# Three stacked attention layers with layer norm, projections and a gate

A Trainium2 kernel in raw Bass, and a series of changes to it. Each change is traced through the code, then its result is given.

The first attention runs over T = 16 context tiles; `schedule` gives act, DVE, pool and the PE a `first`, a `stage` for each of t = 0 to 14 (twelve of them inside a `Fori` of two trips) and a `last`. For each tile act copies `raw` into `x_hi`, and pool (DVE for tile 0) subtracts to get the remainder `x_lo`. From these the PE makes eight projections into `ps` banks 0 and 1, then 16 score groups into banks 2 and 3, and `attend` accumulates into banks 4 to 7. Act evacuates keys, values and scores and takes the exponentials, while DVE and pool do the maxima, sums and normalisation in a ring of six score slots. Every cross-engine order is a counted semaphore, such as `kv_psum` and `kv_evac` for projections, `s_psum` and `s_evac` for scores, and `ctx_hi` and `ctx_lo` for the split context.

## The inputs

The reference program's inputs, by name, type and shape:

~~~text
x: float32 [4, 128, 512]
ctx_1024: float32 [4, 2048, 512]
L0_xattn_Wq: float32 [512, 512]
L0_xattn_bq: float32 [512]
L0_xattn_Wk: float32 [512, 512]
L0_xattn_bk: float32 [512]
L0_xattn_Wv: float32 [512, 512]
L0_xattn_bv: float32 [512]
L0_xattn_Wo: float32 [512, 512]
L0_xattn_bo: float32 [512]
L0_attn_Wq: float32 [512, 512]
L0_attn_Wk: float32 [512, 512]
L0_attn_Wv: float32 [512, 512]
L0_attn_Eq: float32 [129, 32]
L0_attn_Ek: float32 [129, 32]
L0_attn_Ev: float32 [129, 32]
L0_ffn_Wq: float32 [512, 512]
L0_ffn_bq: float32 [512]
L0_ffn_Wk: float32 [512, 512]
L0_ffn_bk: float32 [512]
L0_ffn_Wv: float32 [512, 512]
L0_ffn_bv: float32 [512]
L0_ffn_Wp: float32 [512, 512]
L0_ffn_bp: float32 [512]
L0_ffn_Wr: float32 [15, 512]
L0_ffn_br: float32 [15]
L0_ffn_Ws: float32 [2, 512]
L0_ffn_bs: float32 [2]
L0_ffn_temperature: float32 [16, 1, 1]
L0_ffn_query_embedding: float32 [16, 1, 32]
~~~

## The kernel

This version passes the check below. Parts that the changes do not touch are left out, as marked.

~~~python
from contextlib import ExitStack
import concourse.bass as bass
import numpy as np
from concourse import mybir
F32 = mybir.dt.float32
F32R = mybir.dt.float32r
BF16 = mybir.dt.bfloat16
ACT = mybir.ActivationFunctionType
ALU = mybir.AluOpType
AX = mybir.AxisListType
P = 128
B = 4
D = 512
C = D // P
H = 16
HD = D // H
J = P // HD
G = B * C
SK = 2048
T = SK // P
NR = 15
NG = NR + 2
EPS = 1e-5
SCALE = float(HD) ** -0.5
def program(nc, a, out):
    with ExitStack() as ctx:
        def sb(name, shape, dt=F32):
            return ctx.enter_context(nc.sbuf_tensor(name, shape, dt))
        def sem(name):
            return ctx.enter_context(nc.semaphore(name))
# ... lines 31 to 70 left out
        ps = ctx.enter_context(nc.psum_tensor("ps", [P, 8, 512], F32))
        def half(n, lo, hi):
            return s_buf[:, n, lo:hi, :].rearrange("p (c a) q -> p c (a q)", a=4)
        def as_bf16(t, n):
            return t.rearrange("p a q -> p (a q)").bitcast(BF16)[:, 0:n]
        RING = 6
        groups = s_buf[:, :, :, :].rearrange("p n h q -> p (n h) q")
        EXP_ORDER = (1, 0, 2, 3)
        def scores(k, b):
            n = (B * k + b) % RING
            return groups[:, n * H:(n + 1) * H, :]
# ... lines 82 to 121 left out
        def schedule(eng, first, stage, last):
            first()
            stage(0, 0)
            with eng.Fori(0, (T - 4) // 6) as i:
                for u in range(1, 7):
                    stage(6 * i + u, u % 6)
            stage(T - 3, (T - 3) % 6)
            stage(T - 2, (T - 2) % 6)
            last()
        WEIGHTS = [("Wo1", "kv_psum", 8 * T), ("Wq2", "kv_psum", 8 * T), ("Wk2", "wo_psum", B), ("Wv2", "q2_psum", C),
                   ("Wq3", "k2_psum", C), ("Wk3", "v2_psum", B), ("Wv3", "q3_psum", B), ("Wp3", "k3_psum", C)]
        @block.sync
        def _(sp):
            def load(dst, src, name):
                sp.dma_start(dst, src).then_inc(s[name], 16)
# ... lines 137 to 148 left out
            def ctx_load(t):
                sp.wait_ge(s["ctx_hi"], C * t)
                sp.wait_ge(s["ctx_lo"], C * t)
                load(raw[:], a["ctxT"][t], "ctx_in")
            ctx_load(1)
# ... lines 154 to 156 left out
            def group(dst, r, part, landed):
                for j in range(J):
                    load(dst[r * HD:(r + 1) * HD, j * 2048:(j + 1) * 2048],
                         part[j * HD:(j + 1) * HD].rearrange("p c n -> p (c n)"), landed)
            def k_pack1(n):
                if not (isinstance(n, int) and n == 1):
                    sp.wait_ge(s["s_psum"], 16 * n - 16)
                sp.wait_ge(s["k1_high"], C * n)
                group(k1_pack, 0, k1_parts[0], "k1_pack_in")
                group(k1_pack, 3, k1_parts[0], "k1_pack_in")
                sp.wait_ge(s["k1_mid"], C * n)
                group(k1_pack, 1, k1_parts[1], "k1_pack_in")
                sp.wait_ge(s["k1_low"], C * n)
                group(k1_pack, 2, k1_parts[2], "k1_pack_in")
# ... lines 171 to 188 left out
            def weight_load(n):
                if n == 0:
                    sp.wait_ge(s["ctx_hi"], C * T)
                    sp.wait_ge(s["ctx_lo"], C * T)
                else:
                    sp.wait_ge(s["wsplit_lo"], n)
                load(raw[:], a[WEIGHTS[n][0]], "wraw_in")
            def pack(dst, parts, done, landed):
                sp.wait_ge(s[done], C)
                for r in range(3):
                    for j in range(J):
                        load(dst[r * HD:(r + 1) * HD, j * 2048:(j + 1) * 2048],
                             parts[j * HD:(j + 1) * HD, r].rearrange("p c n -> p (c n)"), landed)
# ... lines 202 to 218 left out
        def _(pe):
            mm = nc.tensor.matmul
            PARTS = ((0, 0), (0, 1), (1, 0))
            x_parts, w_parts = (x_hi, x_lo), (w_hi, w_lo)
            def transposes(y, banks, k):
                for c in range(C):
                    for b in range(B):
                        if c == 0:
                            pe.wait_ge(s["ln_done"], B * k + b + 1)
                        last = nc.tensor.transpose(ps[:, banks + c, b * P:(b + 1) * P], y[:, b, c * P:(c + 1) * P], ident[:])
                    last.then_inc(s["tr_done"], 1)
            def proj_t(slot, bank, done, hg, low_ready=None):
                for n, (u, v) in enumerate(PARTS):
                    if n == 2 and low_ready is not None:
                        pe.wait_ge(s["ctx_lo"], low_ready)
                    for c in range(C):
                        last = mm(ps[:, bank, :], w_parts[v][:, slot, c, hg * P:(hg + 1) * P], x_parts[u][:, c, :],
                                  start=n + c == 0, stop=n == 2 and c == C - 1)
                last.then_inc(done, 1)
            def proj_n(slot, bank, done, b):
                for n, (u, v) in enumerate(PARTS):
                    for c in range(C):
                        last = mm(ps[:, bank, :], x_parts[u][:, c, b * P:(b + 1) * P], w_parts[v][:, slot, c, :],
                                  start=n + c == 0, stop=n == 2 and c == C - 1)
                last.then_inc(done, 1)
            def out_proj(slot, bank, done, b):
                for n, (u, v) in enumerate(PARTS):
                    for c in range(C):
                        last = mm(ps[:, bank, :], x_parts[u][:, b, c * P:(c + 1) * P], w_parts[v][:, slot, c, :],
                                  start=n + c == 0, stop=n == 2 and c == C - 1)
                last.then_inc(done, 1)
            def weight_ready(n):
                pe.wait_ge(s["wsplit_lo"], n + 1)
            def project(t, which):
                for n in which:
                    if n == 0:
                        pe.wait_ge(s["ctx_hi"], C * t + C)
                    if n >= 2 or not (isinstance(t, int) and t == 0):
                        pe.wait_ge(s["kv_evac"], 8 * t + n - 1)
                    if isinstance(t, int) and t == 0 and n % 4 == 0:
                        pe.wait_ge(s["wkv_lo"], 1 + n // 4)
                    if n < 4:
                        proj_t(0, n % 2, s["kv_psum"], n, low_ready=C * t + C if n == 0 else None)
                    else:
                        proj_n(1, n % 2, s["kv_psum"], n - 4)
            def score(t, b, chunks=range(C)):
                for hg in chunks:
                    g = b * C + hg
                    if g == 0:
                        pe.wait_ge(s["k1_pack_in"], 256 * t + 256)
                    if g >= 2 or not (isinstance(t, int) and t == 0):
                        pe.wait_ge(s["s_evac"], 16 * t + g - 1)
                    for j in range(J):
                        n = ((j * C + hg) * B + b) * P
                        dst = ps[:, 2 + g % 2, j * P:(j + 1) * P]
                        mm(dst, k1_pack[:, n:n + P], q1_pack_a[:, n:n + P], start=True, stop=False,
                           skip_group_check=True)
                        last = mm(dst, k1_pack[0:3 * HD, n:n + P], q1_pack_b[:, n:n + P], start=False, stop=True,
                                  skip_group_check=True)
                    last.then_inc(s["s_psum"], 1)
            def attend(t, k, b, first=False, final=False):
                pe.wait_ge(s["v_ready"], B * t + b + 1)
                if b < 3:
                    pe.wait_ge(s["attn_dve"], 3 * t + b + 1)
                else:
                    pe.wait_ge(s["attn_pool"], t + 1)
                for hg in range(C):
                    for j in range(J):
                        h = hg * J + j
                        last = mm(ps[j * HD:(j + 1) * HD, 4 + b, hg * P:(hg + 1) * P],
                                  v_buf[:, k % 2, b, h * HD:(h + 1) * HD], scores(k, b)[:, h, :],
                                  start=first and hg == 0, stop=final and hg == C - 1, skip_group_check=True)
                last.then_inc(s["av_done"], 1)
            def first():
                pe.wait_ge(s["ident_done"], 2)
                transposes(y_ln0, 4, 0)
                pe.wait_ge(s["wq_in"], 16)
                pe.wait_ge(s["x_hi_done"], C)
                for hg in range(C):
                    for c in range(C):
                        last = mm(ps[:, 4 + hg, :], wq_raw[:, c, hg * P:(hg + 1) * P], x_t0[:, c, :],
                                  start=c == 0, stop=c == C - 1)
                    last.then_inc(s["q_psum"], 1)
                project(0, range(8))
                pe.wait_ge(s["q1_pack_in"], 16 * 28)
                score(0, 0)
                project(1, range(4))
                for b in range(1, B):
                    score(0, b)
            def stage(t, k):
                zero = isinstance(t, int) and t == 0
                more = not (isinstance(t, int) and t == T - 2)
                project(t + 1, range(4, 8))
                for n in range(4):
                    score(t + 1, n // 2, (2 * (n % 2), 2 * (n % 2) + 1))
                    if more:
                        project(t + 2, (n,))
                attend(t, k, 0, first=zero)
                score(t + 1, 2)
                attend(t, k, 1, first=zero)
                score(t + 1, 3)
                attend(t, k, 2, first=zero)
                attend(t, k, 3, first=zero)
            def last():
                for b in range(B):
                    attend(T - 1, (T - 1) % 6, b, final=True)
            schedule(pe, first, stage, last)
            weight_ready(0)
            for b in range(B):
                pe.wait_ge(s["x_lo_done"], b + 1)
                out_proj(0, b, s["wo_psum"], b)
            transposes(y_ln, 4, 1)
# ... lines 331 to 342 left out
            def relative(parts, pack, psum_done, drained):
                for n in range(16):
                    drained(n)
                    for i in range(8):
                        r = 8 * n + i
                        rows = pack[0:3 * HD, :].rearrange("p (n q) -> p n q", q=P)[:, :, r]
                        for u in range(3):
                            last = mm(ps[:, n % 8, i * 64:(i + 1) * 64], parts[:, u, P - 1 - r:2 * P - 1 - r], rows,
                                      start=u == 0, stop=u == 2, skip_group_check=True)
                    last.then_inc(psum_done, 1)
            def rk_free(n):
                if n < 4:
                    pe.wait_ge(s["v2_evac"], n + 1)
                elif n < 8:
                    pe.wait_ge(s["kf_evac"], n - 3)
                else:
                    pe.wait_ge(s["rk_evac"], n - 7)
            def rq_free(n):
                if n < 8:
                    pe.wait_ge(s["rk_evac"], 8 + n + 1)
                else:
                    pe.wait_ge(s["rq_evac"], n - 7)
# ... lines 365 to 370 left out
            def logits(b):
                for hg in range(C):
                    g = b * C + hg
                    if g < 4:
                        pe.wait_ge(s["rq_evac"], 8 + g + 1)
                    else:
                        pe.wait_ge(s["lg_done"], g - 3)
                    for j in range(J):
                        mm(ps[:, hg, j * P:(j + 1) * P], s_buf[:, 1, (j * C + hg) * B + b, :], ident[:],
                           start=j == 0, stop=False, is_transpose=True, skip_group_check=True)
                    mm(ps[:, hg, :], k_t[:, hg, b * P:(b + 1) * P], blocks[:, g].rearrange("p j m -> p (j m)"),
                       start=False, stop=True, skip_group_check=True).then_inc(s["lg_psum"], 1)
            def attention_t(b):
                pe.wait_ge(s["exp2"], b + 1)
                for hg in range(C):
                    g = b * C + hg
                    if g < 4:
                        pe.wait_ge(s["rq_evac"], 12 + g + 1)
                    else:
                        pe.wait_ge(s["at_done"], g - 3)
                    for j in range(J):
                        last = nc.tensor.transpose(ps[:, 4 + hg, j * P:(j + 1) * P], lg[:, j * C + hg, b, :], ident[:])
                    last.then_inc(s["at_psum"], 1)
# ... lines 394 to 440 left out
            def logits3(b):
                bank = 4 * (b % 2)
                if b == 0:
                    pe.wait_ge(s["v3_done"], B)
                    pe.wait_ge(s["q3t_evac"], C)
                if b >= 2:
                    pe.wait_ge(s["sub3"], b - 1)
                for hg in range(C):
                    mm(ps[:, bank + hg, :], s_buf[:, 1, 32 + 4 * hg + b, :],
                       blocks[:, b * C + hg].rearrange("p j m -> p (j m)"), start=True, stop=True).then_inc(s["lg3_psum"], 1)
            def attention3_t(b):
                pe.wait_ge(s["exp3"], b + 1)
                if b < 2:
                    pe.wait_ge(s["sub3"], b + 3)
                else:
                    pe.wait_ge(s["at3_done"], C * (b - 1))
                for hg in range(C):
                    g = b * C + hg
                    for j in range(J):
                        last = nc.tensor.transpose(ps[:, 4 * (b % 2) + hg, j * P:(j + 1) * P], s_buf[:, 0, g * J + j, :],
                                                   ident[:])
                    last.then_inc(s["at3_psum"], 1)
# ... lines 463 to 486 left out
                last.then_inc(s["g_psum"], 1)
            weight_ready(7)
            for b in range(B):
                pe.wait_ge(s["ot3_lo"], b + 1)
                out_proj(1, b, s["y_psum"], b)
        @block.scalar
        def _(act):
            copy = nc.scalar.copy
            def ln_std(k):
                act.wait_ge(s["var_done"], k + 1)
                nc.scalar.activation(rstd[:], rstd[:], ACT.Sqrt).then_inc(s["std_done"], 1)
            def weight_hi(n):
                act.wait_ge(s["wraw_in"], 16 * (n + 1))
                act.wait_ge(s[WEIGHTS[n][1]], WEIGHTS[n][2])
                copy(w_hi[:, n % 2], raw[:]).then_inc(s["wsplit_hi"], 1)
            def ctx_split(t, b):
                if b == 0:
                    act.wait_ge(s["ctx_in"], 16 * t + 16)
                if not (isinstance(t, int) and t == 0):
                    act.wait_ge(s["kv_psum"], 8 * t - 3 + b)
                rows = slice(b * P, (b + 1) * P)
                copy(x_hi[:, :, rows], raw[:, :, rows]).then_inc(s["ctx_hi"], 1)
            def kv_copy(t, p, n):
                act.wait_ge(s["kv_psum"], 8 * t + n + 1)
                if n < 4:
                    if not (isinstance(t, int) and t == 0):
                        act.wait_ge(s["k1_low"], C * t)
                    nc.scalar.activation(k_t[:, n, :], ps[:, n % 2, :], ACT.Identity,
                                         bias=cols[:, 1, n:n + 1]).then_inc(s["kv_evac"], 1)
                else:
                    if not (isinstance(t, int) and t <= 1):
                        act.wait_ge(s["av_done"], 4 * (t - 1))
                    copy(v_buf[:, p, n - 4, :], ps[:, n % 2, :]).then_inc(s["kv_evac"], 1)
            def k_high(t, n):
                act.wait_ge(s["kv_evac"], 8 * t + n + 1)
                if n == 0 and not (isinstance(t, int) and t == 0):
                    act.wait_ge(s["k1_pack_in"], 256 * t)
                copy(k1_high[:, n, :], k_t[:, n, :]).then_inc(s["k1_high"], 1)
            def k_mid(t, n):
                act.wait_ge(s["k1_rest"], C * t + n + 1)
                copy(k1_parts[1][:, n, :], k_t[:, n, :]).then_inc(s["k1_mid"], 1)
            def s_copy(t, k, b, chunks=range(C)):
                for hg in chunks:
                    g = b * C + hg
                    if hg == 0 and not (isinstance(t, int) and B * t + b < RING):
                        act.wait_ge(s["av_done"], B * t + b + 1 - RING)
                    act.wait_ge(s["s_psum"], 16 * t + g + 1)
                    copy(scores(k, b)[:, hg * J:(hg + 1) * J, :], ps[:, 2 + g % 2, :]).then_inc(s["s_evac"], 1)
            def exp(t, k, b):
                act.wait_ge(s["sub_done"], 4 * t + EXP_ORDER.index(b) + 1)
                part = scores(k, b)
                nc.scalar.activation(part, part, ACT.Exp).then_inc(s["exp_done"], 1)
            def first():
                ln_std(0)
                for c in range(C):
                    act.wait_ge(s["tr_done"], c + 1)
                    copy(x_t0[:, c, :], ps[:, 4 + c, :]).then_inc(s["x_hi_done"], 1)
                act.wait_ge(s["wk_in"], 16)
                copy(w_hi[:, 0], wk_raw).then_inc(s["wkv_hi"], 1)
                for b in range(B):
                    ctx_split(0, b)
                act.wait_ge(s["wv_in"], 16)
                copy(w_hi[:, 1], wv_raw).then_inc(s["wkv_hi"], 1)
                act.wait_ge(s["bq_done"], 1)
                act.wait_ge(s["wkv_lo"], 2)
                for hg in range(C):
                    act.wait_ge(s["q_psum"], hg + 1)
                    nc.scalar.activation(q1_float[:, hg, :], ps[:, 4 + hg, :], ACT.Identity,
                                         bias=bq_scaled[:, hg:hg + 1], scale=SCALE).then_inc(s["q1_float"], 1)
                    act.wait_ge(s["q1_float"], hg + 1)
                    copy(q1_parts[0][:, hg, :], q1_float[:, hg, :]).then_inc(s["q1_high"], 1)
                for hg in range(C):
                    act.wait_ge(s["q1_rest"], hg + 1)
                    copy(q1_parts[1][:, hg, :], q1_float[:, hg, :]).then_inc(s["q1_mid"], 1)
                act.wait_ge(s["cols_in"], 16)
                act.wait_ge(s["tab_l"], 2)
                act.wait_ge(s["ln_done"], B)
                for n in range(8):
                    kv_copy(0, 0, n)
                    if n < C:
                        k_high(0, n)
                    if 1 <= n <= C:
                        k_mid(0, n - 1)
                for b in range(B):
                    ctx_split(1, b)
                s_copy(0, 0, 0)
                for n in range(C):
                    kv_copy(1, 1, n)
                    k_high(1, n)
                s_copy(0, 0, 1)
                k_mid(1, 0)
                k_mid(1, 1)
                s_copy(0, 0, 2)
                k_mid(1, 2)
                s_copy(0, 0, 3)
                k_mid(1, 3)
            def stage(t, k):
                more = not (isinstance(t, int) and t == T - 2)
                k1 = (k + 1) % 6
                for b in range(B):
                    kv_copy(t + 1, k1 % 2, C + b)
                    if more:
                        ctx_split(t + 2, b)
                    if b < 3:
                        exp(t, k, EXP_ORDER[b])
                if isinstance(t, int) and t == 0:
                    act.wait_ge(s["pos_done"], 1)
                s_copy(t + 1, k1, 0, (0, 1))
                exp(t, k, EXP_ORDER[3])
                for n in range(C):
                    if more:
                        kv_copy(t + 2, k % 2, n)
                    if n < 3:
                        s_copy(t + 1, k1, (n + 1) // 2, (2, 3) if n % 2 == 0 else (0, 1))
                    if more:
                        k_high(t + 2, n)
                if more:
                    k_mid(t + 2, 0)
                    k_mid(t + 2, 1)
                s_copy(t + 1, k1, 2)
                if more:
                    k_mid(t + 2, 2)
                s_copy(t + 1, k1, 3)
                if more:
                    k_mid(t + 2, 3)
            def last():
                weight_hi(0)
                for b in EXP_ORDER:
                    exp(T - 1, (T - 1) % 6, b)
            schedule(act, first, stage, last)
            def split_hi(c, bank):
                copy(x_hi[:, c, :], ps[:, bank, :]).then_inc(s["x_hi_done"], 1)
            for b in range(B):
                act.wait_ge(s["av_done"], B * (T - 1) + b + 1)
# ... lines 621 to 631 left out
            for hg in range(C):
                act.wait_ge(s["q2_psum"], hg + 1)
                copy(k_t[:, hg, :], ps[:, hg, :]).then_inc(s["q2_evac"], 1)
                act.wait_ge(s["q2_evac"], hg + 1)
                copy(q_parts[:, 0, hg, :], k_t[:, hg, :]).then_inc(s["qh"], 1)
            for hg in range(C):
                act.wait_ge(s["qr"], hg + 1)
                copy(q_parts[:, 1, hg, :], q_rest[:, hg, :]).then_inc(s["qm"], 1)
            weight_hi(3)
            kf = v_buf[:, 0]
            for hg in range(C):
                act.wait_ge(s["k2_psum"], hg + 1)
                copy(kf[:, hg, :], ps[:, 4 + hg, :]).then_inc(s["kf_evac"], 1)
                act.wait_ge(s["kf_evac"], hg + 1)
                copy(k_parts[:, 0, hg, :], kf[:, hg, :]).then_inc(s["kh"], 1)
            for hg in range(C):
                act.wait_ge(s["kr"], hg + 1)
                copy(k_parts[:, 1, hg, :], kf[:, hg, :]).then_inc(s["km"], 1)
            weight_hi(4)
            for b in range(B):
                act.wait_ge(s["v2_psum"], b + 1)
                copy(v_buf[:, 1, b, :], ps[:, b, :]).then_inc(s["v2_evac"], 1)
            weight_hi(5)
            for n in range(16):
# ... lines 656 to 658 left out
            def exp2(b):
                act.wait_ge(s["sub2"], b + 1)
                part = lg[:, :, b, :]
                nc.scalar.activation(part, part, ACT.Exp, scale=SCALE).then_inc(s["exp2"], 1)
            def at_copy(b):
                for hg in range(C):
                    act.wait_ge(s["at_psum"], C * b + hg + 1)
                    copy(probs_t[:, C * b + hg, :, :], ps[:, 4 + hg, :]).then_inc(s["at_done"], 1)
            exp2(0)
            exp2(1)
# ... lines 669 to 675 left out
            for b in range(B):
                act.wait_ge(s["av2"], b + 1)
                copy(k_t[:, b, :], ps[:, b, :]).then_inc(s["ot2_evac"], 1)
            ln_std(2)
            for c in range(C):
# ... lines 681 to 687 left out
            for hg in range(C):
                act.wait_ge(s["k3_psum"], hg + 1)
                for j in range(J // 2, J):
                    rows = slice(j * HD, (j + 1) * HD)
                    nc.scalar.activation(blocks[rows, hg::C, j, :], ps[rows, 4 + hg, :].rearrange("p (b q) -> p b q", b=B),
                                         ACT.Identity, bias=cols[rows, 2, hg:hg + 1]).then_inc(s["k3_blocks_act"], 1)
            weight_hi(7)
            act.wait_ge(s["q3t_psum"], 1)
            for c in range(C):
                copy(s_buf[:, 1, 32 + 4 * c:36 + 4 * c, :], ps[:, 4 + c, :]).then_inc(s["q3t_evac"], 1)
            def exp3(b):
                act.wait_ge(s["sub3"], b + 1)
                part = s_buf[:, 0, b * H:(b + 1) * H, :]
                nc.scalar.activation(part, part, ACT.Exp, scale=SCALE).then_inc(s["exp3"], 1)
            def at3_copy(b):
                for hg in range(C):
                    act.wait_ge(s["at3_psum"], C * b + hg + 1)
                    copy(probs_t[:, C * b + hg, :, :], ps[:, 4 * (b % 2) + hg, :]).then_inc(s["at3_done"], 1)
            exp3(0)
            exp3(1)
# ... lines 708 to 713 left out
            for b in range(B):
                act.wait_ge(s["av3"], b + 1)
                copy(k_t[:, b, :], ps[:, b, :]).then_inc(s["ot3_evac"], 1)
            for b in range(B):
                act.wait_ge(s["ot3_done"], b + 1)
                copy(x_hi[:, b, :], k_t[:, b, :]).then_inc(s["ot3_hi"], 1)
            act.wait_ge(s["g_sub"], 2)
            nc.scalar.activation(gate[:], gate[:], ACT.Exp).then_inc(s["g_exp"], 1)
        @block.gpsimd
        def _(pool):
# ... lines 724 to 728 left out
            for n, parts in enumerate((ek_parts, eq_parts)):
# ... lines 730 to 732 left out
                pool.wait_ge(s["tab_h"], n + 1)
                pool.tensor_tensor(t, t, u, ALU.subtract).then_inc(s["tab_r"], 1)
                pool.wait_ge(s["tab_r"], n + 1)
                pool.tensor_copy(v, t).then_inc(s["tab_m"], 1)
                pool.wait_ge(s["tab_m"], n + 1)
                pool.tensor_tensor(w, t, v, ALU.subtract).then_inc(s["tab_l"], 1)
            pool.wait_ge(s["bv_in"], 16)
            def k_rest(t, n):
                pool.wait_ge(s["k1_high"], C * t + n + 1)
                pool.tensor_tensor(k_t[:, n, :], k_t[:, n, :], k1_high[:, n, :], ALU.subtract).then_inc(s["k1_rest"], 1)
            def k_low(t, n):
                pool.wait_ge(s["k1_mid"], C * t + n + 1)
                pool.tensor_tensor(k1_parts[2][:, n, :], k_t[:, n, :], k1_parts[1][:, n, :],
                                   ALU.subtract).then_inc(s["k1_low"], 1)
            def v_bias(t, p):
                for b in range(B):
                    pool.wait_ge(s["kv_evac"], 8 * t + 4 + b + 1)
                    pool.tensor_tensor(v_buf[:, p, b, :], v_buf[:, p, b, :], bv_all, ALU.add).then_inc(s["v_ready"], 1)
            def ctx_split(t):
                for b in range(B):
                    pool.wait_ge(s["ctx_hi"], B * t + b + 1)
                    rows = slice(b * P, (b + 1) * P)
                    pool.tensor_tensor(x_lo[:, :, rows], raw[:, :, rows], x_hi[:, :, rows],
                                       ALU.subtract).then_inc(s["ctx_lo"], 1)
            def weight_lo(n):
                pool.wait_ge(s["wsplit_hi"], n + 1)
                pool.tensor_tensor(w_lo[:, n % 2], raw[:], w_hi[:, n % 2], ALU.subtract).then_inc(s["wsplit_lo"], 1)
            def sum_first(t, k):
                pool.wait_ge(s["exp_done"], 4 * t + EXP_ORDER.index(0) + 1)
                acc = pool_tmp.rearrange("p (h q) -> p h q", q=P)
                part = scores(k, 0)
                pool.tensor_tensor(acc, part[:, 0:8], part[:, 8:16], ALU.add).then_inc(s["zadd"], 1)
                for n, w in enumerate((4, 2)):
                    pool.wait_ge(s["zadd"], 3 * t + n + 1)
                    pool.tensor_tensor(acc[:, 0:w], acc[:, 0:w], acc[:, w:2 * w], ALU.add).then_inc(s["zadd"], 1)
                pool.wait_ge(s["zadd"], 3 * t + 3)
                if not (isinstance(t, int) and t == 0):
                    pool.wait_ge(s["z_done"], t)
                pool.tensor_tensor(z_part[:, 0], acc[:, 0], acc[:, 1], ALU.add).then_inc(s["zpool"], 1)
            def normalise(t, k):
                pool.wait_ge(s["r_ready"], t + 1)
                part = scores(k, 3)
                r = r_all[:, :].rearrange("p (o q) -> p o q", o=1).broadcast_to([P, H, P])
                pool.tensor_tensor(part, part, r, ALU.mult).then_inc(s["attn_pool"], 1)
            def first():
                k_rest(0, 0)
                for n in range(C):
                    if n + 1 < C:
                        k_rest(0, n + 1)
                    k_low(0, n)
                ctx_split(1)
                v_bias(0, 0)
                for n in range(C):
                    k_rest(1, n)
                for n in range(C):
                    k_low(1, n)
            def stage(t, k):
                more = not (isinstance(t, int) and t == T - 2)
                if more:
                    ctx_split(t + 2)
                sum_first(t, k)
                if more:
                    for n in range(3):
                        k_rest(t + 2, n)
                normalise(t, k)
                if more:
                    k_rest(t + 2, 3)
                    for n in range(C):
                        k_low(t + 2, n)
                v_bias(t + 1, 1 - k % 2)
            def last():
                weight_lo(0)
                sum_first(T - 1, (T - 1) % 6)
                normalise(T - 1, (T - 1) % 6)
                pool.wait_ge(s["x_in"], 32)
                pool.wait_ge(s["bo_in"], 16)
                bo = bo_all.rearrange("p (o e) -> p o e", o=1).broadcast_to([P, B, D])
                pool.tensor_tensor(x_res[:], x_res[:], bo, ALU.add).then_inc(s["xb_done"], 1)
                pool.wait_ge(s["s_psum"], 16 * T)
                pool.memset(blocks[:], 0.0).then_inc(s["qzero"], 1)
# ... lines 813 to 826 left out
        def _(dve):
            tt = nc.vector.tensor_tensor
            def layer_norm(k, ready):
# ... lines 830 to 835 left out
                dve.wait_ge(s["mv_done"], B * (k + 1))
                nc.vector.tensor_scalar(rstd[:], mean_var[:, :, 1], EPS, None, ALU.add).then_inc(s["var_done"], 1)
                dve.wait_ge(s["std_done"], k + 1)
                nc.vector.reciprocal(rstd[:], rstd[:]).then_inc(s["rstd_done"], 1)
                dve.wait_ge(s["rstd_done"], k + 1)
                for b in range(B):
                    y = y_ln0 if k == 0 else y_ln
                    nc.vector.tensor_scalar(y[:, b, :], x_res[:, b, :], mean_var[:, b, 0:1], rstd[:, b:b + 1],
                                            ALU.subtract, ALU.mult).then_inc(s["ln_done"], 1)
            dve.wait_ge(s["x_in"], 16)
            layer_norm(0, lambda b: None)
            dve.wait_ge(s["cols_in"], 16)
            nc.vector.tensor_scalar(bq_scaled[:], cols[:, 0, :], SCALE, None, ALU.mult).then_inc(s["bq_done"], 1)
            dve.wait_ge(s["wkv_hi"], 1)
            tt(w_lo[:, 0], wk_raw, w_hi[:, 0], ALU.subtract).then_inc(s["wkv_lo"], 1)
            for b in range(B):
                dve.wait_ge(s["ctx_hi"], b + 1)
                rows = slice(b * P, (b + 1) * P)
                tt(x_lo[:, :, rows], raw[:, :, rows], x_hi[:, :, rows], ALU.subtract).then_inc(s["ctx_lo"], 1)
            dve.wait_ge(s["wkv_hi"], 2)
            tt(w_lo[:, 1], wv_raw, w_hi[:, 1], ALU.subtract).then_inc(s["wkv_lo"], 1)
            for hg in range(C):
                dve.wait_ge(s["q1_high"], hg + 1)
                tt(q1_float[:, hg, :], q1_float[:, hg, :], q1_parts[0][:, hg, :], ALU.subtract).then_inc(s["q1_rest"], 1)
            for hg in range(C):
                dve.wait_ge(s["q1_mid"], hg + 1)
                tt(q1_parts[2][:, hg, :], q1_float[:, hg, :], q1_parts[1][:, hg, :], ALU.subtract).then_inc(s["q1_low"], 1)
            dve.wait_ge(s["rel_in"], 32)
            tt(eq_rel, eq_rel, ek_rel, ALU.mult).then_inc(s["pos_mul"], 1)
            dve.wait_ge(s["pos_mul"], 1)
            nc.vector.tensor_reduce(pos[:], eq_rel, AX.X, ALU.add).then_inc(s["pos_done"], 1)
            dve.wait_ge(s["small_in"], 48)
            nc.vector.scalar_tensor_tensor(soft[:, 0], temp[:], -1.0, temp[:], ALU.mult, ALU.min).then_inc(s["soft_a"], 1)
            def over_heads(t):
                return t[:, :].rearrange("p (o q) -> p o q", o=1).broadcast_to([P, H, P])
            def maxima(t, k):
                for b in range(B):
                    dve.wait_ge(s["s_evac"], 16 * t + 4 * b + 4)
                    nc.vector.tensor_reduce(m_part[:, b, :], scores(k, b).rearrange("p h q -> p q h"),
                                            AX.X, ALU.max).then_inc(s["max_done"], 1)
                dve.wait_ge(s["max_done"], 4 * t + 4)
                nc.vector.tensor_reduce(m_all[:], m_part[:, :, :].rearrange("p b q -> p q b"), AX.X,
                                        ALU.max).then_inc(s["m_ready"], 1)
            def softmax(t, k):
                dve.wait_ge(s["m_ready"], t + 1)
                for b in EXP_ORDER:
                    part = scores(k, b)
                    tt(part, part, over_heads(m_all), ALU.subtract).then_inc(s["sub_done"], 1)
                for b in range(1, B):
                    dve.wait_ge(s["exp_done"], 4 * t + EXP_ORDER.index(b) + 1)
                    nc.vector.tensor_reduce(z_part[:, b, :], scores(k, b).rearrange("p h q -> p q h"),
                                            AX.X, ALU.add).then_inc(s["sum_dve"], 1)
# ... lines 888 to 891 left out
                dve.wait_ge(s["z_done"], t + 1)
                if not (isinstance(t, int) and t == 0):
                    dve.wait_ge(s["attn_pool"], t)
                nc.vector.reciprocal(r_all[:], z_all[:]).then_inc(s["r_ready"], 1)
# ... lines 896 to 899 left out
            def first():
                maxima(0, 0)
            def stage(t, k):
                softmax(t, k)
                maxima(t + 1, (k + 1) % 6)
            def last():
                softmax(T - 1, (T - 1) % 6)
            schedule(dve, first, stage, last)
            def split_lo(c, bank, n):
                dve.wait_ge(s["x_hi_done"], C * n + c + 1)
                tt(x_lo[:, c, :], ps[:, bank, :], x_hi[:, c, :], ALU.subtract).then_inc(s["x_lo_done"], 1)
            for b in range(B):
                split_lo(b, 4 + b, 1)
            dve.wait_ge(s["xb_done"], 1)
            def residual1(b):
                dve.wait_ge(s["wo_psum"], b + 1)
                tt(x_res[:, b, :], ps[:, b, :], x_res[:, b, :], ALU.add).then_inc(s["x1_done"], 1)
                dve.wait_ge(s["x1_done"], b + 1)
# ... lines 918 to 922 left out
            for hg in range(C):
                dve.wait_ge(s["qh"], hg + 1)
                tt(q_rest[:, hg, :], k_t[:, hg, :], q_parts[:, 0, hg, :], ALU.subtract).then_inc(s["qr"], 1)
            for hg in range(C):
                dve.wait_ge(s["qm"], hg + 1)
                tt(q_parts[:, 2, hg, :], q_rest[:, hg, :], q_parts[:, 1, hg, :], ALU.subtract).then_inc(s["ql"], 1)
            dve.wait_ge(s["qzero"], 1)
            kf = v_buf[:, 0]
            for hg in range(C):
                dve.wait_ge(s["kf_evac"], hg + 1)
                for j in range(J):
                    rows = slice(j * HD, (j + 1) * HD)
                    nc.vector.tensor_copy(blocks[rows, hg::C, j, :],
                                          kf[rows, hg, :].rearrange("p (b q) -> p b q", b=B)).then_inc(s["k2_blocks"], 1)
                dve.wait_ge(s["kh"], hg + 1)
                dve.wait_ge(s["k2_blocks"], 4 * hg + 4)
                tt(kf[:, hg, :], kf[:, hg, :], k_parts[:, 0, hg, :], ALU.subtract).then_inc(s["kr"], 1)
            for hg in range(C):
                dve.wait_ge(s["km"], hg + 1)
                tt(k_parts[:, 2, hg, :], kf[:, hg, :], k_parts[:, 1, hg, :], ALU.subtract).then_inc(s["kl"], 1)
            dve.wait_ge(s["pos_done"], 1)
            dve.wait_ge(s["attn_dve"], 3 * T)
# ... lines 945 to 950 left out
            def keys(t, b):
                return t[:, b * H:(b + 1) * H].rearrange("p (h o) -> p h o", o=1).broadcast_to([P, H, P])
            lg4 = s_buf[:, 0].rearrange("p (j c b) q -> p j c b q", j=J, c=C)
            for b in range(B):
# ... lines 955 to 962 left out
                dve.wait_ge(s["max2"], b + 1)
                tt(part, part, keys(rmax, b), ALU.subtract).then_inc(s["sub2"], 1)
            for b in range(B):
                dve.wait_ge(s["exp2"], b + 1)
# ... lines 967 to 983 left out
            def residual2(b):
                dve.wait_ge(s["back_mul"], b + 1)
                tt(x_res[:, b, :], x_res[:, b, :], v_buf[:, 0, b, :], ALU.add).then_inc(s["x2_done"], 1)
                dve.wait_ge(s["x2_done"], b + 1)
# ... lines 988 to 1004 left out
            for hg in range(C):
                dve.wait_ge(s["k3_psum"], hg + 1)
                for j in range(J // 2):
                    rows = slice(j * HD, (j + 1) * HD)
                    nc.vector.tensor_scalar(blocks[rows, hg::C, j, :],
                                            ps[rows, 4 + hg, :].rearrange("p (b q) -> p b q", b=B),
                                            cols[rows, 2, hg:hg + 1], None, ALU.add).then_inc(s["k3_blocks"], 1)
            dve.wait_ge(s["q3_rsp"], 1)
            dve.wait_ge(s["qe_done"], 1)
# ... lines 1014 to 1022 left out
            for b in range(B):
# ... lines 1024 to 1027 left out
                dve.wait_ge(s["max3"], b + 1)
                tt(s_buf[:, 0, b * H:(b + 1) * H, :], part, keys(rmax, b), ALU.subtract).then_inc(s["sub3"], 1)
            for b in range(B):
                dve.wait_ge(s["exp3"], b + 1)
# ... lines 1032 to 1043 left out
            for b in range(B):
                dve.wait_ge(s["ot3_hi"], b + 1)
                tt(x_lo[:, b, :], k_t[:, b, :], x_hi[:, b, :], ALU.subtract).then_inc(s["ot3_lo"], 1)
            for b in range(B):
                dve.wait_ge(s["g_psum"], b + 1)
# ... lines 1049 to 1053 left out
            dve.wait_ge(s["g_max"], 2)
            tt(routed, routed, gtmp[:, :, 0:1].broadcast_to([P, B, NR]), ALU.subtract).then_inc(s["g_sub"], 1)
            tt(shared, shared, gtmp[:, :, 1:2].broadcast_to([P, B, 2]), ALU.subtract).then_inc(s["g_sub"], 1)
            dve.wait_ge(s["g_exp"], 1)
            for b in range(B):
# ... lines 1059 to 1084 left out
def kernel(**inputs):
    import concourse.bacc as bacc
    from concourse.bass_utils import run_bass_kernel_spmd
    f = {k: np.asarray(v) for k, v in inputs.items()}
    def chunks(w):
        return w.reshape(C, P, -1).transpose(1, 0, 2)
    rel = np.clip(np.arange(P)[:, None] - np.arange(P)[None, :], -64, 64) + 64
    span = np.arange(2 * P - 1)
    arrays = {
# ... lines 1094 to 1101 left out
        "EkTab": np.tile(f["L0_attn_Ek"][np.clip(127 - span, -64, 64) + 64].T, (3, 1)),
        "EqTab": np.tile(f["L0_attn_Eq"][np.clip(span - 127, -64, 64) + 64].T, (3, 1)),
# ... lines 1104 to 1112 left out
    aps = {k: nc.dram_tensor("in_" + k, v.shape, mybir.dt.from_np(v.dtype), kind="ExternalInput").ap()
           for k, v in arrays.items()}
    out = nc.dram_tensor("out", (B, P, D), F32, kind="ExternalOutput").ap()
# ... lines 1116 to 1119 left out
~~~

## The check

Each version is built for the chip and then run in the instruction-level simulator with its race detector on. The run must end, and the outputs must be finite and agree with the reference within bounds. A version can fail by a data race (a PSUM bank conflict among them), a semaphore race, a deadlock, NaN or inf, wrong values, a read of memory that it has not written, or a refusal by the build. The simulator fills memory that was never written with NaN and refuses most reads of bytes that still belong to an earlier tile.

## Change 1, to the kernel above

~~~diff
--- before.py
+++ after.py
@@ -307,12 +307,11 @@
                     score(0, b)
             def stage(t, k):
                 zero = isinstance(t, int) and t == 0
-                more = not (isinstance(t, int) and t == T - 2)
                 project(t + 1, range(4, 8))
-                for n in range(4):
-                    score(t + 1, n // 2, (2 * (n % 2), 2 * (n % 2) + 1))
-                    if more:
-                        project(t + 2, (n,))
+                score(t + 1, 0)
+                if not (isinstance(t, int) and t == T - 2):
+                    project(t + 2, range(4))
+                score(t + 1, 1)
                 attend(t, k, 0, first=zero)
                 score(t + 1, 2)
                 attend(t, k, 1, first=zero)
~~~

In the PE's `stage`, the change replaces the loop that alternates half-`score` calls with single `project` steps by a full `score(t + 1, 0)`, then `project(t + 2, range(4))`, then a full `score(t + 1, 1)`. Two things are to be checked: whether act's unchanged interleaving of `s_copy` and `kv_copy` forms no circular wait with this order, and whether `s_evac` and `kv_evac` still protect each reused `ps` bank.

The PE now issues groups g = 0 to 3 of tile `t + 1`, steps n = 0 to 3 of tile `t + 2`, then groups 4 to 7. Act copies groups 0 and 1, step 0, groups 2 and 3, step 1, groups 4 and 5, step 2, groups 6 and 7, step 3. Groups 2 and 3 need only copies 0 and 1. Steps 0 and 1 need copies of steps 6 and 7 of tile `t + 1`, made at the head of act's stage; step 0 also needs the split of tile `t + 2`, which act makes there too and pool makes first in its stage. Steps 2 and 3 need the copies of steps 0 and 1, the later one behind groups 2 and 3, already issued, and `k_high(t + 2, 0)`, whose `k1_pack_in` count 256(t + 2) group 0 has already met. Groups 4 to 7 need copies 2 to 5, which wait on nothing later. No circle closes.

For the banks, `score` waits for `16 * t + g - 1` on `s_evac`, which is group g - 2, the previous user of bank `2 + g % 2`. `project` waits for `8 * t + n - 1` on `kv_evac`, step n - 2 in bank `n % 2`. Act's copies still run in rising g and rising n, 16 and 8 per tile, so each count names the same copy.

Verdict: it passes the check.

Result: the version passed the check.

## Change 2, to the kernel above

This one passes the check and is taken as given; a later change starts from it.

~~~diff
--- before.py
+++ after.py
@@ -567,8 +567,8 @@
                         k_high(0, n)
                     if 1 <= n <= C:
                         k_mid(0, n - 1)
-                for b in range(B):
-                    ctx_split(1, b)
+                for c in range(C):
+                    ctx_split(1, c)
                 s_copy(0, 0, 0)
                 for n in range(C):
                     kv_copy(1, 1, n)
~~~

## Change 3, on top of change 1

~~~diff
--- before.py
+++ after.py
@@ -261,8 +261,8 @@
                         proj_t(0, n % 2, s["kv_psum"], n, low_ready=C * t + C if n == 0 else None)
                     else:
                         proj_n(1, n % 2, s["kv_psum"], n - 4)
-            def score(t, b, chunks=range(C)):
-                for hg in chunks:
+            def score(t, b):
+                for hg in range(C):
                     g = b * C + hg
                     if g == 0:
                         pe.wait_ge(s["k1_pack_in"], 256 * t + 256)
@@ -498,13 +498,12 @@
                 act.wait_ge(s["wraw_in"], 16 * (n + 1))
                 act.wait_ge(s[WEIGHTS[n][1]], WEIGHTS[n][2])
                 copy(w_hi[:, n % 2], raw[:]).then_inc(s["wsplit_hi"], 1)
-            def ctx_split(t, b):
-                if b == 0:
+            def ctx_split(t, c):
+                if c == 0:
                     act.wait_ge(s["ctx_in"], 16 * t + 16)
-                if not (isinstance(t, int) and t == 0):
-                    act.wait_ge(s["kv_psum"], 8 * t - 3 + b)
-                rows = slice(b * P, (b + 1) * P)
-                copy(x_hi[:, :, rows], raw[:, :, rows]).then_inc(s["ctx_hi"], 1)
+                    if not (isinstance(t, int) and t == 0):
+                        act.wait_ge(s["kv_psum"], 8 * t)
+                copy(x_hi[:, c, :], raw[:, c, :]).then_inc(s["ctx_hi"], 1)
             def kv_copy(t, p, n):
                 act.wait_ge(s["kv_psum"], 8 * t + n + 1)
                 if n < 4:
@@ -524,8 +523,8 @@
             def k_mid(t, n):
                 act.wait_ge(s["k1_rest"], C * t + n + 1)
                 copy(k1_parts[1][:, n, :], k_t[:, n, :]).then_inc(s["k1_mid"], 1)
-            def s_copy(t, k, b, chunks=range(C)):
-                for hg in chunks:
+            def s_copy(t, k, b):
+                for hg in range(C):
                     g = b * C + hg
                     if hg == 0 and not (isinstance(t, int) and B * t + b < RING):
                         act.wait_ge(s["av_done"], B * t + b + 1 - RING)
@@ -542,8 +541,8 @@
                     copy(x_t0[:, c, :], ps[:, 4 + c, :]).then_inc(s["x_hi_done"], 1)
                 act.wait_ge(s["wk_in"], 16)
                 copy(w_hi[:, 0], wk_raw).then_inc(s["wkv_hi"], 1)
-                for b in range(B):
-                    ctx_split(0, b)
+                for c in range(C):
+                    ctx_split(0, c)
                 act.wait_ge(s["wv_in"], 16)
                 copy(w_hi[:, 1], wv_raw).then_inc(s["wkv_hi"], 1)
                 act.wait_ge(s["bq_done"], 1)
@@ -566,8 +565,8 @@
                         k_high(0, n)
                     if 1 <= n <= C:
                         k_mid(0, n - 1)
-                for b in range(B):
-                    ctx_split(1, b)
+                for c in range(C):
+                    ctx_split(1, c)
                 s_copy(0, 0, 0)
                 for n in range(C):
                     kv_copy(1, 1, n)
@@ -582,23 +581,25 @@
             def stage(t, k):
                 more = not (isinstance(t, int) and t == T - 2)
                 k1 = (k + 1) % 6
-                for b in range(B):
-                    kv_copy(t + 1, k1 % 2, C + b)
-                    if more:
-                        ctx_split(t + 2, b)
-                    if b < 3:
-                        exp(t, k, EXP_ORDER[b])
+                kv_copy(t + 1, k1 % 2, 4)
+                kv_copy(t + 1, k1 % 2, 5)
+                exp(t, k, 1)
+                kv_copy(t + 1, k1 % 2, 6)
+                exp(t, k, 0)
+                kv_copy(t + 1, k1 % 2, 7)
+                if more:
+                    for c in range(C):
+                        ctx_split(t + 2, c)
                 if isinstance(t, int) and t == 0:
                     act.wait_ge(s["pos_done"], 1)
-                s_copy(t + 1, k1, 0, (0, 1))
-                exp(t, k, EXP_ORDER[3])
-                for n in range(C):
-                    if more:
+                s_copy(t + 1, k1, 0)
+                exp(t, k, 2)
+                exp(t, k, 3)
+                if more:
+                    for n in range(C):
                         kv_copy(t + 2, k % 2, n)
-                    if n < 3:
-                        s_copy(t + 1, k1, (n + 1) // 2, (2, 3) if n % 2 == 0 else (0, 1))
-                    if more:
                         k_high(t + 2, n)
+                s_copy(t + 1, k1, 1)
                 if more:
                     k_mid(t + 2, 0)
                     k_mid(t + 2, 1)
@@ -748,11 +749,9 @@
                     pool.wait_ge(s["kv_evac"], 8 * t + 4 + b + 1)
                     pool.tensor_tensor(v_buf[:, p, b, :], v_buf[:, p, b, :], bv_all, ALU.add).then_inc(s["v_ready"], 1)
             def ctx_split(t):
-                for b in range(B):
-                    pool.wait_ge(s["ctx_hi"], B * t + b + 1)
-                    rows = slice(b * P, (b + 1) * P)
-                    pool.tensor_tensor(x_lo[:, :, rows], raw[:, :, rows], x_hi[:, :, rows],
-                                       ALU.subtract).then_inc(s["ctx_lo"], 1)
+                for c in range(C):
+                    pool.wait_ge(s["ctx_hi"], C * t + c + 1)
+                    pool.tensor_tensor(x_lo[:, c, :], raw[:, c, :], x_hi[:, c, :], ALU.subtract).then_inc(s["ctx_lo"], 1)
             def weight_lo(n):
                 pool.wait_ge(s["wsplit_hi"], n + 1)
                 pool.tensor_tensor(w_lo[:, n % 2], raw[:], w_hi[:, n % 2], ALU.subtract).then_inc(s["wsplit_lo"], 1)
@@ -847,10 +846,9 @@
             nc.vector.tensor_scalar(bq_scaled[:], cols[:, 0, :], SCALE, None, ALU.mult).then_inc(s["bq_done"], 1)
             dve.wait_ge(s["wkv_hi"], 1)
             tt(w_lo[:, 0], wk_raw, w_hi[:, 0], ALU.subtract).then_inc(s["wkv_lo"], 1)
-            for b in range(B):
-                dve.wait_ge(s["ctx_hi"], b + 1)
-                rows = slice(b * P, (b + 1) * P)
-                tt(x_lo[:, :, rows], raw[:, :, rows], x_hi[:, :, rows], ALU.subtract).then_inc(s["ctx_lo"], 1)
+            for c in range(C):
+                dve.wait_ge(s["ctx_hi"], c + 1)
+                tt(x_lo[:, c, :], raw[:, c, :], x_hi[:, c, :], ALU.subtract).then_inc(s["ctx_lo"], 1)
             dve.wait_ge(s["wkv_hi"], 2)
             tt(w_lo[:, 1], wv_raw, w_hi[:, 1], ALU.subtract).then_inc(s["wkv_lo"], 1)
             for hg in range(C):
~~~

The change splits each context tile by chunk `c` instead of by row block on act, pool and DVE, regroups act's `stage`, and drops the `chunks` parameters. Two things are to be checked: whether the one wait on `kv_psum` at `8 * t` covers every matmul still reading `x_hi` or `x_lo`, and whether act's new order of `kv_copy`, `ctx_split`, `exp` and `s_copy` forms no circular wait.

`project` raises `kv_psum` eight times a tile, so `8 * t` counts every step of tiles 0 to t - 1, all the loop's matmuls that read the old `x_hi` and `x_lo`; the subtraction that reads the old `x_hi` is itself awaited by step 0 on `ctx_lo`. The wait stands at c == 0; the Trainium skill's PSUM page calls ScalarE's queue strict FIFO, so copies 1 to 3 follow it. Pool's chunk c waits for `C * t + c + 1`, raised by the copy that wrote exactly `x_hi[:, c, :]`. Its write of `x_lo[:, c, :]` therefore also follows `8 * t`. DVE pairs `c + 1` with chunk c for tile 0.

Act's stage copies steps 4 to 7, splits tile `t + 2`, then copies groups 0 to 3, steps 0 to 3 and groups 4 to 7, the PE's own order; each reused bank needs only the copy two before. Copying step 7 already meets the split's `kv_psum` wait. The exponentials keep order 1, 0, 2, 3, and DVE raises `sub_done` four times before it waits on `exp_done`. All four precede `s_copy(t + 1, k1, 2)`, whose `av_done` count 4t + 1 is `attend(t, k, 0)`, issued before `score(t + 1, 2)`. Nothing waits in a circle.

Verdict: it passes the check.

Result: the version passed the check.

## Change 4, on top of change 2

~~~diff
--- before.py
+++ after.py
@@ -567,8 +567,8 @@
                         k_high(0, n)
                     if 1 <= n <= C:
                         k_mid(0, n - 1)
-                for c in range(C):
-                    ctx_split(1, c)
+                for b in range(B):
+                    ctx_split(1, b)
                 s_copy(0, 0, 0)
                 for n in range(C):
                     kv_copy(1, 1, n)
@@ -749,11 +749,9 @@
                     pool.wait_ge(s["kv_evac"], 8 * t + 4 + b + 1)
                     pool.tensor_tensor(v_buf[:, p, b, :], v_buf[:, p, b, :], bv_all, ALU.add).then_inc(s["v_ready"], 1)
             def ctx_split(t):
-                for b in range(B):
-                    pool.wait_ge(s["ctx_hi"], B * t + b + 1)
-                    rows = slice(b * P, (b + 1) * P)
-                    pool.tensor_tensor(x_lo[:, :, rows], raw[:, :, rows], x_hi[:, :, rows],
-                                       ALU.subtract).then_inc(s["ctx_lo"], 1)
+                for c in range(C):
+                    pool.wait_ge(s["ctx_hi"], C * t + c + 1)
+                    pool.tensor_tensor(x_lo[:, c, :], raw[:, c, :], x_hi[:, c, :], ALU.subtract).then_inc(s["ctx_lo"], 1)
             def weight_lo(n):
                 pool.wait_ge(s["wsplit_hi"], n + 1)
                 pool.tensor_tensor(w_lo[:, n % 2], raw[:], w_hi[:, n % 2], ALU.subtract).then_inc(s["wsplit_lo"], 1)
~~~

The change restores `b` over `range(B)` in act's `first` and makes pool's `ctx_split` subtract by chunk `c` across all rows instead of by row block. Two things are to be checked: whether `ctx_hi` at `C * t + c + 1` means that all of `x_hi[:, c, :]` is written, and whether the PE has finished reading the previous tile's `x_lo[:, c, :]` by then.

Act's `ctx_split(1, b)` writes `x_hi[:, :, rows]`: all four chunks, but only 128 of the 512 positions on the last axis, with one `ctx_hi` increment per block. Tile 0 leaves the count at 4. Pool's c = 0 for tile 1 waits for `C * t + c + 1` = 5 and then reads `x_hi[:, 0, :]`, all 512 positions. Count 5 vouches for b = 0 alone, positions 0 to 127. Positions 128 to 255 come from b = 1, a copy that itself waits for `kv_psum` at 8 - 3 + 1 = 6 and raises `ctx_hi` to 6. No line places that write before pool's read, which can subtract tile 0's high part. This is a data race on `x_hi`, and a chip would suffer it too.

The second place holds for tile 1, since act's `kv_copy(0, 0, 7)` has already waited for `kv_psum` at 8, but it is broken from tile 2 on. In `stage`, `ctx_split(t + 2, 0)` follows `kv_psum` at 8(t + 1) + 5, steps 0 to 4 of tile `t + 1`. Steps 5 to 7 can still be reading `x_lo` blocks 1 to 3, yet pool's c = 0 stores all 512 positions of `x_lo[:, 0, :]`. The read of `x_hi` is met first because it already fails at tile 1.

Verdict: it fails with a data race.

Result: the version failed with a data race.

~~~text
RaceCondition: Single-core race (core 0)
READ(x_hi) without proper synchronization with prior op WRITE(x_hi) which is Activation instruction #41, but this READ is only synchronized with Activation instructions through #40.
Prior Instruction I-5942 : ACT TensorCopy wait:S[kv_psum]>=6 out=[dt.float32r@x_hi_set+128:[[2048, 128], [512, 4], [1, 128]]] in=[dt.float32@raw_set+128:[[2048, 128], [512, 4], [1, 128]]]  update:S[ctx_hi]++1
Current Instruction I-7651 :  PL TensorTensor wait:S[ctx_hi]>=5 out=[dt.float32r@x_lo_set:[[2048, 128], [1, 512]]] in=[dt.float32@raw_set:[[2048, 128], [1, 512]], dt.float32r@x_hi_set:[[2048, 128], [1, 512]]] op=AluOpType.subtract  update:S[ctx_lo]++1
~~~
